# A change to a kernel

A Trainium2 kernel in raw Bass. Each change is traced through the code before it is run; then its result is given, and at the end why.

## The inputs

From the reference program:

~~~python
kernel_name = 'mk_seq_preln_d1_jaxref_r4_96f8ed'
_drawn_inputs = setup_inputs
def setup_inputs(seed: int=0):
    np.random.seed(seed)
    _w = jnp.asarray
    def _L0_attn_setup():
        import jax, jax.numpy as jnp
        import numpy as np
        B, T, D = (2, 512, 256)
        H = 16
        HD = D // H
        WINDOW = 128
        N_GLOBAL = 1
        SCALE = 1.0 / np.sqrt(HD)
        def _attend_mask(T):
            idx = jnp.arange(T)
            dist = jnp.abs(idx[:, None] - idx[None, :])
            attend = dist <= WINDOW
            glb = idx < N_GLOBAL
            attend = attend | glb[:, None] | glb[None, :]
            return attend
        key = jax.random.key(seed)
        ks = jax.random.split(key, 5)
        scale_w = 1.0 / np.sqrt(D)
        return {'x': jax.random.normal(ks[0], (B, T, D), dtype=jnp.float32), 'Wq': jax.random.normal(ks[1], (D, D), dtype=jnp.float32) * scale_w, 'Wk': jax.random.normal(ks[2], (D, D), dtype=jnp.float32) * scale_w, 'Wv': jax.random.normal(ks[3], (D, D), dtype=jnp.float32) * scale_w, 'Wo': jax.random.normal(ks[4], (D, D), dtype=jnp.float32) * scale_w}
    _L0_attn_in = _L0_attn_setup()
    def _L0_ffn_setup():
        import jax, jax.numpy as jnp
        import numpy as np
        def _bitlinear(x, w_latent):
            scale = jax.lax.stop_gradient(jnp.clip(jnp.mean(jnp.abs(w_latent), axis=1, keepdims=True), 1e-05, None))
            tern = jnp.clip(jnp.round(w_latent / scale), -1.0, 1.0)
            w = w_latent + jax.lax.stop_gradient(tern - w_latent)
            return x @ (w * scale).T
        key = jax.random.key(seed)
        ks = jax.random.split(key, 6)
        dim, hidden, rank = (256, 1024, 16)
        B, S = (4, 1024)
        x = jax.random.normal(ks[0], (B, S, dim), dtype=jnp.float32)
        w_fc = 0.02 * jax.random.normal(ks[1], (hidden, dim), dtype=jnp.float32)
        w_proj = 0.02 * jax.random.normal(ks[2], (dim, hidden), dtype=jnp.float32)
        u = 0.02 * jax.random.normal(ks[3], (hidden, rank), dtype=jnp.float32)
        v = 0.02 * jax.random.normal(ks[4], (rank, dim), dtype=jnp.float32)
        fast_b = jax.random.normal(ks[5], (rank, rank), dtype=jnp.float32)
        gate = jnp.float32(0.05)
        return {'x': x, 'fast_b': fast_b, 'w_fc': w_fc, 'w_proj': w_proj, 'u': u, 'v': v, 'gate': gate}
    _L0_ffn_in = _L0_ffn_setup()
    _d = {'L0_attn_x': _L0_attn_in['x'], 'L0_attn_Wq': _L0_attn_in['Wq'], 'L0_attn_Wk': _L0_attn_in['Wk'], 'L0_attn_Wv': _L0_attn_in['Wv'], 'L0_attn_Wo': _L0_attn_in['Wo'], 'L0_ffn_fast_b': _L0_ffn_in['fast_b'], 'L0_ffn_w_fc': _L0_ffn_in['w_fc'], 'L0_ffn_w_proj': _L0_ffn_in['w_proj'], 'L0_ffn_u': _L0_ffn_in['u'], 'L0_ffn_v': _L0_ffn_in['v'], 'L0_ffn_gate': _L0_ffn_in['gate']}
    _x0 = _d['L0_attn_x']
    _d['L0_attn_x'] = jax.random.normal(jax.random.fold_in(jax.random.key(seed), 1), (4, 2048, 256), dtype=_x0.dtype)
    del _x0
    return _d
def setup_inputs(seed=0):
    import zlib
    import numpy as np
    out = dict(_drawn_inputs(seed))
    spreads = {}
    factors = {'L0_ffn_fast_b': 8.0, 'L0_ffn_u': 8.0, 'L0_ffn_v': 8.0}
    for name, (base, spread) in spreads.items():
        noise = np.random.default_rng([zlib.crc32(name.encode()), seed]).standard_normal(out[name].shape)
        drawn = base * np.exp(spread * noise) if base else spread * noise
        out[name] = jnp.asarray(drawn.astype(out[name].dtype))
    for name, factor in factors.items():
        out[name] = (out[name] * factor).astype(out[name].dtype)
    return out
~~~

## The kernel

This version passes the check below. Parts that the changes do not touch are left out, as marked.

~~~python
from contextlib import ExitStack
import numpy as np
import concourse.bass as bass
from concourse import mybir
ACT = mybir.ActivationFunctionType
ALU = mybir.AluOpType
AX = mybir.AxisListType
F32 = mybir.dt.float32
F32R = mybir.dt.float32r
BF16 = mybir.dt.bfloat16
P = 128
B, T, D = 4, 2048, 256
H, HD = 16, 16
HID = 1024
RANK = 16
# ... lines 16 to 18 left out
GT = 512
TB = GT // P
G = N // GT
# ... lines 22 to 28 left out
DMA = 16
HIGH, MID, LOW = 0, 1, 2
# ... lines 31 to 35 left out
SHIFT_ROWS = 3
NQ = 4
UPG = H // NQ
UNITS = G * UPG
# ... lines 40 to 50 left out
        self.ring, self.turn = g % 4, g // 4
        self.batch, self.of_batch = g // GB, g % GB
def wait(eng, sem, value):
    if value > 0:
        eng.wait_ge(sem, value)
# ... lines 56 to 58 left out
def step(body, i):
# ... lines 60 to 65 left out
class Norm:
    def __init__(self, nc, ctx, name, outer=None, powers=0):
        self.powers = powers
        def sb(n, shape):
            return ctx.enter_context(nc.sbuf_tensor(f"{name}_{n}", shape, F32))
# ... lines 71 to 79 left out
        self.shift = sb("shift", [P, 2, TB])
        self.eps = sb("eps", [P, 1])
        self.s_step, self.s_sd, self.s_back, self.s_shift, self.s_scaled, self.s_power = (
            (outer or ctx).enter_context(nc.semaphore(f"{name}_{n}")) for n in ("step", "sd", "back", "shift", "scaled", "power"))
# ... lines 84 to 121 left out
    def rstd_power(self, v, q):
        ve = self.ve[:, q.par, :]
        for step, out in enumerate((self.r0[:], self.rs[:, q.par])):
            v.wait_ge(self.s_power, 4 * step + 2)
            v.tensor_tensor(self.t0[:], ve, self.r0[:], ALU.mult).then_inc(self.s_power, 1)
            v.wait_ge(self.s_power, 4 * step + 3)
            v.tensor_tensor(self.t0[:], self.t0[:], self.r0[:], ALU.mult).then_inc(self.s_power, 1)
            v.wait_ge(self.s_power, 4 * step + 4)
            v.tensor_scalar(self.t0[:], self.t0[:], -0.5, 1.5, ALU.mult, ALU.add).then_inc(self.s_power, 1)
            v.wait_ge(self.s_power, 4 * step + 5)
# ... lines 132 to 184 left out
def block_mask(pool, tile, groups, size, base, sem, value=1.0):
# ... lines 186 to 193 left out
    sem[1] = start + 3
def stage_project(nc, x, attn_w, q_dram, k_dram, va_dram, o_dram, weights, sh):
    NB, QR, VS = T // P, 32, VROW + VW
    with ExitStack() as ctx:
        def sb(name, shape, dt=F32):
            return ctx.enter_context(nc.sbuf_tensor(f"p_{name}", shape, dt))
        def sem(name):
            return ctx.enter_context(nc.semaphore(f"p_{name}"))
# ... lines 202 to 219 left out
        rest = sb("rest", [P, 2 * KT, GT])
        weights.begin_early(nc, ctx)
        ident = sb("ident", [P, P])
# ... lines 223 to 232 left out
        row, s_row = sh.row, sh.s_row0
# ... lines 234 to 241 left out
        s_w, s_id, s_ones, s_tile1 = [sem(f"weights_in{w}") for w in range(3)], sem("ident"), sem("ones"), sem("ones_tile")
# ... lines 243 to 248 left out
        s_high, s_rest, s_mid, s_low, s_vout = (
            sem("high"), sem("rest"), sem("mid"), sem("low"), sem("v_out"))
# ... lines 251 to 269 left out
        def _(sp):
# ... lines 271 to 312 left out
            sp.dma_start(o_dram[0:N:T, :], row[:].rearrange("b h e -> b (h e)")).then_inc(s_row, DMA)
        @block.gpsimd
        def _(pool):
# ... lines 316 to 337 left out
            def body(at):
                if q := at(LP):
                    for u in range(2 * KT):
                        pool.wait_ge(s_mid, q.g * 4 + u + 1)
                        pool.tensor_tensor(part_of(q, u, LOW), rest[:, u, :].rearrange("p (n e) -> p n e", e=P),
                                           part_of(q, u, MID), ALU.subtract).then_inc(s_low, 1)
# ... lines 344 to 366 left out
        def _(pe):
# ... lines 368 to 404 left out
            def body(at):
                def turn():
# ... lines 407 to 419 left out
                for u in range(2 * KT):
                    if u == KT + 1:
                        turn()
                    if q:
# ... lines 424 to 428 left out
                        wait(pe, s_rest, (q.g - 1) * 4 + u + 1)
# ... lines 430 to 448 left out
            pe.wait_ge(s_rest, G * 2 * KT)
# ... lines 450 to 453 left out
            pe.transpose(turn_bank[0:B * H, 0:P], m_tok[:], ident[:]).then_inc(s_rpe, 1)
# ... lines 455 to 468 left out
        def _(act):
# ... lines 470 to 478 left out
            def body(at):
# ... lines 480 to 486 left out
                def mid(u):
                    act.wait_ge(s_rest, q.g * 4 + u + 1)
                    act.activation(part_of(q, u, MID), rest[:, u, :].rearrange("p (n e) -> p n e", e=P), ACT.Copy
                                   ).then_inc(s_mid, 1)
                def v(b):
                    act.wait_ge(s_v, q.g * TB + b + 1)
                    act.activation(va[:, bass.ds(q.g * TB + b, 1), :].rearrange("p a (h e) -> p (a h) e", e=VW)
                                   [:, :, 0:HD],
                                   v_bank[b % 2][:, 0:D + H].rearrange("p (h e) -> p h e", e=HD),
                                   ACT.Copy).then_inc(s_vout, 1)
# ... lines 497 to 519 left out
                if t and t.g == 0:
                    act.wait_ge(s_wlo, 1)
                    act.activation(wq_t[:].rearrange("p k n -> p (k n)"), w_bank[0][:], ACT.Copy).then_inc(s_whi, 1)
                if t:
                    wait(act, s_v, (t.g - 2) * TB + TB)
                    for k in range(KT):
                        act.wait_ge(s_t, t.g * KT + k + 1)
                        act.activation(xt_hi[:, t.par, k, :], t_bank[k][:], ACT.Copy).then_inc(s_hi, 1)
# ... lines 528 to 554 left out
        def _(dve):
# ... lines 556 to 574 left out
            dve.tensor_scalar(x0n[:], x0[:], x0_mv[:, 0:1], x0_rs[:], ALU.subtract, ALU.mult).then_inc(s_x0v, 1)
# ... lines 576 to 585 left out
            def body(at):
# ... lines 587 to 590 left out
                def rest_of(u):
# ... lines 592 to 600 left out
                    ins.then_inc(s_rest, 1)
                if q and q.g == 0:
                    dve.wait_ge(s_whi, 4)
                    dve.tensor_tensor(wv_lo[:, 0, :, 0:D], w_bank[2][:].rearrange("p (k n) -> p k n", k=KT),
                                      wv_hi[:, 0, :, 0:D].bitcast(F32), ALU.subtract).then_inc(s_wlo, 1)
                    dve.wait_ge(s_chi, 1)
                    dve.tensor_tensor(wv_lo[:, :, :, D:D + H],
                                      c_bank[:, 0:KT * B * H].rearrange("p (k b h) -> p b k h", k=KT, b=B),
                                      wv_hi[:, :, :, D:D + H].bitcast(F32), ALU.subtract).then_inc(s_clo, 1)
                if q:
                    rest_of(0)
                if first:
                    dve.wait_ge(s_x[n.ring], (n.turn + 1) * DMA)
# ... lines 614 to 622 left out
                if t:
                    for k in range(KT):
                        dve.wait_ge(s_hi, t.g * KT + k + 1)
                        dve.tensor_tensor(xt_lo[:, t.par, k, :], t_bank[k][:],
                                          xt_hi[:, t.par, k, :].bitcast(F32), ALU.subtract).then_inc(s_lo, 1)
# ... lines 628 to 668 left out
            dve.tensor_scalar(m_diag[:], ident[0:B * H, 0:B * H], m_neg[:, 0:1], None, ALU.mult).then_inc(s_rv, 1)
# ... lines 670 to 685 left out
            dve.tensor_copy(row[:], total_bank[0:B, 0:VROW].rearrange("b (h e) -> b h e", h=H)[:, :, 0:HD]
                            ).then_inc(s_rv, 1)
class Unit:
    def __init__(self, n):
        self.n, self.i = n, n % UPB
        self.gi, self.hq, self.batch = self.i // UPG, n % UPG, n // UPB
        self.g, self.gpar = n // UPG, n // UPG % 2
        self.p0, self.q, self.upar, self.uhalf = n % P0_BUFS, n % Q_BUFS, n % 2, n // 2
        self.ghalf = self.g // 2
def march(body, lags):
    for i in range(UNITS + lags):
        body(lambda lag, i=i: Unit(i - lag) if 0 <= i - lag < UNITS else None)
SCORE_TILES = ((0, 0, 1, 0, 3), (0, 3, 4, 3, 1),
               (1, 0, 0, 0, 2), (1, 2, 3, 2, 2),
               (2, 0, -1, 0, 1), (2, 1, 2, 1, 3))
HEAD_COLS = 3 * GT
CUT_AHEAD, CUT_BEHIND, CUT_STEP = 0, 2, 3
SUM_ORDER = (1, -1, 2, 4, 0, 3)
# ... lines 704 to 718 stand in the diff
def in_group(gi, kb):
    return not (gi == 0 and kb == -1) and not (gi == GB - 1 and kb == TB)
class Weights:
    WORDS = 4 * KT * HID // 2 + 2 * KT * D + HID + 2 * KT * P + 2 * D + MH
    def __init__(self, nc, outer, wo, fast_b, w_fc, w_proj, u, v, gate):
        def sem(name):
            return outer.enter_context(nc.semaphore(f"w_{name}"))
        with ExitStack() as place:
            def sb(name, shape, dt=F32R):
                return place.enter_context(nc.sbuf_tensor(f"w_{name}", shape, dt))
# ... lines 729 to 742 left out
    def begin(self, nc, ctx, ident, ones, ring):
        def sb(name, shape, dt=F32):
            return ctx.enter_context(nc.sbuf_tensor(f"z_{name}", shape, dt))
        self.nc, self.ident, self.ones, self.ring = nc, ident, ones, ring
# ... lines 747 to 757 left out
        self.ident, self.ring = ident, ring
# ... lines 759 to 834 left out
    def dve_low(self, dve):
# ... lines 836 to 849 left out
        dve.tensor_tensor(self.v_t[:, :, 0, 32:32 + RANK], self.v_low[:],
                          self.v_t[:, :, 0, 0:RANK].bitcast(F32), ALU.subtract).then_inc(self.s_lo, 1)
        dve.wait_ge(self.s_pc, 1)
        dve.tensor_tensor(self.wo_lo[:].rearrange("p k n -> p (k n)"), self.ring[0][:],
                          self.wo_hi[:].bitcast(F32).rearrange("p k n -> p (k n)"), ALU.subtract).then_inc(self.s_lo, 1)
# ... lines 855 to 899 left out
    def act_wo(self, act):
        act.wait_ge(self.s_pt, 1)
        act.activation(self.wo_hi[:].rearrange("p k n -> p (k n)"), self.ring[0][:], ACT.Copy).then_inc(self.s_pc, 1)
    def act_w1(self, act, n):
        k, c = n // 2, n % 2 * GT
        act.wait_ge(self.s_pt, 3 + n)
        act.activation(self.w1_t[:, k, c:c + GT], self.ring[(2 + n) % 4][:], ACT.Copy).then_inc(self.s_pc, 1)
    def act_u(self, act, n):
        act.wait_ge(self.s_pt, 7 + n)
        act.activation(self.u_t[:, n * GT:(n + 1) * GT], self.ring[2 + n][:], ACT.Copy).then_inc(self.s_pc, 1)
# ... lines 910 to 914 left out
    def act_mag(self, act):
        act.wait_ge(self.s_pt, 13)
        act.activation(self.mag_row[:], self.ring[0][:], ACT.Copy).then_inc(self.s_pc, 1)
class Shared:
    def __init__(self, nc, outer, ctx, row, band, weights_words):
        def sb(name, shape, dt=F32):
            return ctx.enter_context(nc.sbuf_tensor(f"e_{name}", shape, dt))
        def sem(name):
            return outer.enter_context(nc.semaphore(f"e_{name}"))
        self.nc, self.row, self.band = nc, row, band
        with ExitStack() as place:
            def over(name, shape, dt=F32):
                return place.enter_context(nc.sbuf_tensor(f"f_{name}", shape, dt))
# ... lines 928 to 950 left out
        self.ident = sb("ident", [P, P])
# ... lines 952 to 960 left out
        psum = ctx.enter_context(nc.psum_tensor("e_psum", [P, 8, GT], F32))
        self.banks = [psum[:, i, :] for i in range(8)]
        self.score = [psum[:, 0:2, :].rearrange("p a n -> p (a n)"), psum[:, 2, :]]
        self.sum_bank, self.turn = self.banks[4], [self.banks[i] for i in (3, 5, 6, 7)]
        self.s_score, self.s_exp, self.s_sum, self.s_sumout, self.s_s_read, self.s_tile_read = (
            sem("score"), sem("exp"), sem("sum"), sem("sum_out"), sem("s_read"), sem("tile_read"))
# ... lines 967 to 969 left out
        self.s_band, self.s_zero, self.s_ones = sem("band"), sem("zero"), [sem(f"ones{q}") for q in range(UPG)]
    def keep(self, nc, ctx):
        ctx.enter_context(nc.sbuf_tensor("e_place", [P, self.words], F32))
    LOADS = 1 + len(SINGLES[0])
    @staticmethod
    def chunks_of(u):
        if u.gi == GB - 1:
            return [(u.batch + 1, 0)] if u.batch + 1 < B else []
        return [(u.batch, c) for c in ((0, 1) if u.n < UPG else (u.gi + 1,))]
    def load_unit(self, sp, u, q_dram, k_dram):
        landed = self.s_load[u.q]
        m, i = u.hq // 2, u.hq % 2
        places = [(1, k_dram[b * GB + c:b * GB + c + 1, i, :, :, :, m], self.kt[u.hq][:, :, c * KGT:(c + 1) * KGT])
                  for b, c in self.chunks_of(u)]
        places += [(0, q_dram[u.g:u.g + 1, i, :, :, :, m], self.qw[u.q])]
        for which, src, dst in places:
            src = src.rearrange("a d s h t -> (a d) s h t")
            sp.dma_start(dst[0:PARTS * HD], src.rearrange("d s h t -> (d s) h t")).then_inc(landed, DMA)
            for n, part in enumerate(SINGLES[which]):
                sp.dma_start(dst[(PARTS + n) * HD:(PARTS + n + 1) * HD], src[:, PLACE[which][part]]
                             ).then_inc(landed, DMA)
    def loaded(self, u):
# ... lines 992 to 1000 stand in the diff
    def pool_band(self, pool):
        band = self.band
        pool.memset(band[:], 0.0).then_inc(self.s_band, 1)
        pool.wait_ge(self.s_band, 1)
        for cols, sign in ((slice(1, KPITCH), 1), (slice(2 * KPITCH + 1, WINDOW), -1)):
            ins = pool.affine_select(out=band[:, cols], in_=band[:, cols], compare_op=ALU.is_ge, fill=NEG,
                                     base=0, pattern=[[sign, P]], channel_multiplier=-sign)
# ... lines 1008 to 1013 left out
    def pe_sums_turned(self, pe, u):
        pe.wait_ge(self.s_sumout, u.n + 1)
        for t in range(TB):
            ins = pe.transpose(self.turned_bank(u)[:, t * P:t * P + P],
                               self.sums[:, u.upar, t * P:t * P + P], self.ident[:])
        ins.then_inc(self.s_s, 1)
    def act_sums_read(self, act, u):
# ... lines 1021 to 1023 left out
        act.activation(self.turned[:, u.upar],
                       self.turned_bank(u).rearrange("p (t h e) -> p t h e", t=TB, h=NQ)
                       [:, :, :, 0:VW], ACT.Copy).then_inc(self.s_s_read, 1)
    def dve_denominators(self, dve, u):
        dve.wait_ge(self.s_den, u.n + 1)
        dve.reciprocal(self.rden[:, u.upar], self.den[:, u.upar]).then_inc(self.s_rden, 1)
def stage_attend(nc, outer, block, q_dram, k_dram, va_dram, o_dram, sh, weights, feed):
    with ExitStack() as ctx:
        def sb(name, shape, dt=F32):
            return ctx.enter_context(nc.sbuf_tensor(f"a_{name}", shape, dt))
        def sem(name):
            return outer.enter_context(nc.semaphore(f"a_{name}"))
        kt, qw, ident, sums, turned, p0, t0, den, rden, num, ob = (
            sh.kt, sh.qw, sh.ident, sh.sums, sh.turned, sh.p0, sh.t0, sh.den, sh.rden, sh.num, sh.ob)
        vw = sb("v", [P, 2, TB + 2, VROW])
        v0 = sb("v0", [P, VROW])
# ... lines 1040 to 1049 stand in the diff
        s_init, s_ident, s_gate0 = sem("init"), sem("ident"), sem("gate0")
# ... lines 1051 to 1057 stand in the diff
        s_high, s_rest, s_mid, s_low = sem("m_high"), sem("m_rest"), sem("m_mid"), sem("m_low")
        s_d0, s_p0 = sem("d0"), sem("p0")
        s_cut = sem("cut")
        s_t0, s_gate = sem("t0"), sem("gate")
        s_o = sh.s_o
        def stored(u):
            return (u.batch * (3, 2)[u.gpar] + (0, 0, 2, 1)[u.gi]) * DMA
# ... lines 1065 to 1068 left out
            return (1 if gi == 0 else 0), (TB + 1 if gi == GB - 1 else TB + 2)
        @block.sync
        def _(sp):
            def body(at):
                if u := at(L_SHIFT):
                    if u.n < Q_BUFS:
                        sp.wait_ge(s_zero, u.n + 1)
# ... lines 1076 to 1083 stand in the diff
                    sp.dma_start(vw[:, u.gpar, lo:hi, :],
                                 va_dram[bass.ds(u.g * GT + (lo - 1) * P, (hi - lo) * P), :]
                                 .rearrange("(w p) n -> p w n", p=P)).then_inc(s_v[u.gpar], DMA)
                if (u := at(L_SHIFT)) and u.gi == 0:
                    wait(sp, s_t0, u.n - UPG + 1)
                    cols = slice(u.hq * NQ * VW, (u.hq + 1) * NQ * VW)
                    sp.dma_start(v0[:, cols], va_dram[bass.ds(u.batch * T, 1), cols].to_broadcast((P, NQ * VW))
                                 ).then_inc(s_v0[u.hq], DMA)
                if (u := at(0)) and u.n >= PRELOADED:
                    wait(sp, s_score, (u.n - Q_BUFS) * CHUNKS + CHUNKS)
                    sh.load_unit(sp, u, q_dram, k_dram)
                if (u := at(L_SHIFT)) and u.n == UNITS - 2:
                    sp.wait_ge(sh.s_row0, DMA)
                    feed.load_o(sp, Group(0))
                if (u := at(L_SHIFT)) and u.n == UNITS - 1:
                    feed.load_x(sp, Group(0))
                if (u := at(L_OUT)) and u.hq == UPG - 1 and u.n < UNITS - 1:
                    sp.wait_ge(s_o, u.n + 1)
                    dst = o_dram[bass.ds(u.g * GT, GT), :].rearrange("(t p) d -> p t d", p=P)
                    if u.gi == 0:
                        sp.dma_start(dst[1:P, 0], ob[1:P, u.gpar, 0]).then_inc(s_out[u.gpar], DMA)
                        sp.dma_start(dst[:, 1:TB], ob[:, u.gpar, 1:TB]).then_inc(s_out[u.gpar], DMA)
                    else:
                        sp.dma_start(dst, ob[:, u.gpar]).then_inc(s_out[u.gpar], DMA)
            march(body, L_OUT)
        @block.gpsimd
        def _(pool):
            identity(pool, ident[:], s_ident)
# ... lines 1112 to 1116 left out
            for q in range(1, UPG):
                sh.ones_filled(pool, q)
            for q in range(1, UPG):
                pool.wait_ge(s_ones[q], 1)
            def cut(u, half, side):
# ... lines 1122 to 1124 left out
                blocks = pe_w[:, u.upar].rearrange("p (a c q) -> p a c q", a=2, q=P)[:, half, first::CUT_STEP, :]
# ... lines 1126 to 1128 left out
            def body(at):
                um, us, uo = at(L_SHIFT), at(L_SCORE), at(L_OUT)
                if um:
                    pool.wait_ge(s_mid, um.n + 1)
                    pool.tensor_tensor(shift[:, um.upar, LOW, :], rest[:], shift[:, um.upar, MID, :], ALU.subtract
                                       ).then_inc(s_low, 1)
                    pool.wait_ge(s_tile_read, um.n * TILES + TILES)
# ... lines 1136 to 1142 stand in the diff
                    pool.tensor_tensor(den[:, uo.upar], turned[:, uo.upar, :, :, HD],
                                       p0[:, uo.p0].rearrange("p h t -> p t h"), ALU.add).then_inc(s_den, 1)
                if us:
                    pool.wait_ge(s_p0, us.n + 1)
                    if us.gi == 0:
                        pool.tensor_tensor(p0[:, us.p0], p0[:, us.p0], gate0[:], ALU.mult).then_inc(s_gate, 1)
                        pool.wait_ge(s_gate, us.batch * UPG + us.hq + 1)
                        pool.wait_ge(s_v0[us.hq], (us.batch + 1) * DMA)
                    wait(pool, s_num, us.n - 2)
                    values = v0[:, us.hq * NQ * VW:(us.hq + 1) * NQ * VW].rearrange("p (h e) -> p h e", h=NQ)
                    pool.tensor_tensor(
                        t0[:, us.n % 3], values[:, :, 0:HD].unsqueeze(1).broadcast_to([P, TB, NQ, HD]),
                        p0[:, us.p0].rearrange("p h t -> p t h").unsqueeze(3).broadcast_to([P, TB, NQ, HD]),
                        ALU.mult).then_inc(s_t0, 1)
                if uo:
                    pool.tensor_tensor(num[:, uo.upar], turned[:, uo.upar, :, :, 0:HD], t0[:, uo.n % 3], ALU.add
                                       ).then_inc(s_num, 1)
                if us:
                    if us.n == UNITS - 1:
                        feed.norm.power(pool, Group(0))
                    cut(us, 0, 0)
                if uo:
                    pool.wait_ge(s_num, uo.n + 1)
                    pool.wait_ge(s_rden, uo.n + 1)
                    if uo.hq == 0:
                        wait(pool, s_out[uo.gpar], stored(uo))
                    o = ob[:, uo.gpar].rearrange("p t (h e) -> p t h e", e=HD)[:, :, uo.hq * NQ:(uo.hq + 1) * NQ, :]
                    pool.tensor_tensor(o, num[:, uo.upar], rden[:, uo.upar].unsqueeze(3).broadcast_to([P, TB, NQ, HD]),
                                       ALU.mult).then_inc(s_o, 1)
                if us:
                    cut(us, 0, 1)
                    cut(us, 1, 0)
                    cut(us, 1, 1)
            march(body, L_OUT)
# ... lines 1177 to 1209 stand in the diff
                    if not ux:
                        return
                    if j == 0:
                        pe.wait_ge(s_load[ux.q], sh.loaded(ux))
                    bank_read(TURN_OF_TILE[j])
                    t, h = divmod(j, NQ)
                    start, lo, hi = keys_of(ux.gi, t)
                    pe.matmul(sh.tile_bank(ux, j)[:, lo:hi],
                              qw[ux.q][0:SLOT_ROWS, h, t * P:t * P + P],
                              kt[ux.hq][0:SLOT_ROWS, h, start + lo:start + hi], start=True, stop=True
                              ).then_inc(s_tile, 1)
                def score_bank(n):
                    if not us:
                        return
                    h, third = divmod(n, 3)
                    if n == 0:
                        if us.n == 0:
# ... lines 1227 to 1233 stand in the diff
                        wait(pe, s_exp, us.n * CHUNKS + 2 * h)
                    tiles = [x for x in SCORE_TILES if x[0] == third and in_group(us.gi, x[2])]
                    for _, col, kb, qb, m in tiles:
                        k0 = (us.gi * TB + kb) * KPITCH + 1
                        c0 = third % 2 * GT + col * P
                        ins = pe.matmul(
                            score[third // 2][:, c0:c0 + m * P],
                            kt[us.hq][:, h, k0:k0 + P],
                            qw[us.q][:, h, qb * P:(qb + m) * P], start=True, stop=True)
                    if third >= 1:
                        ins.then_inc(s_score, 1)
                def sum_block(o):
                    if not up:
                        return
                    kb = SUM_ORDER[o]
                    if o == 0:
                        pe.wait_ge(s_cut, up.n * 4 + 4)
                        wait(pe, s_sumout, up.n)
                        if up.hq == 0:
                            pe.wait_ge(s_v[up.gpar], (up.ghalf + 1) * DMA)
                    if in_group(up.gi, kb):
                        third, col, _, qb, m = [x for x in SCORE_TILES if x[2] == kb][0]
                        for j in range(NQ):
                            c0 = j * HEAD_COLS + third * GT + col * P
                            h = up.hq * NQ + j
                            ins = pe.matmul(sum_bank[32 * j:32 * j + VW, qb * P:(qb + m) * P],
                                            vw[:, up.gpar, kb + 1, h * VW:h * VW + VW],
                                            pe_w[:, up.upar, c0:c0 + m * P], start=(o == 0),
# ... lines 1262 to 1264 left out
                for j in range(TILES):
                    max_tile(j)
                    if ux and ux.n == 0 and j in (1, 3):
                        pe.wait_ge(s_ident, 2)
                        weights.pe_w1(pe, 2 + j // 2)
                    if ux and ux.n == 0 and j in (5, 7):
                        weights.pe_u(pe, j // 2 - 2)
                    if ux and ux.n == 0 and j in (9, 11, 13, 15):
                        weights.pe_w2(pe, j // 2 - 4)
                    if ux and ux.n == 1 and j == 3:
                        weights.pe_mag(pe)
                    for kind, n in AFTER_TILE[j]:
                        if kind == "score":
# ... lines 1278 to 1285 stand in the diff
                        feed.pe_turn_o(pe, Group(0))
                    if us and us.n == UNITS - 2 and j == TILES - 1:
                        feed.pe_attention(pe, Group(0))
                    if us and us.n == UNITS - 1 and j == TILES - 1:
                        feed.pe_turn_o(pe, Group(1))
                    if up and up.n == UNITS - 1 and j == TILES - 1:
                        feed.pe_turn_norm(pe, Group(0))
                        feed.pe_attention(pe, Group(1))
            march(body, L_OUT - 1)
        @block.scalar
        def _(act):
            act.wait_ge(s_ident, 2)
            act.activation(kt[0][SLOT_ROWS:P].bitcast(F32).rearrange("p h t -> p (h t)"),
                           ident[SLOT_ROWS:P, 0:1].broadcast_to([P - SLOT_ROWS, NQ * KROW // 2]), ACT.Copy,
# ... lines 1300 to 1304 left out
            for n in range(4):
                weights.act_w2(act, n)
            def body(at):
                us, um, uo = at(L_SCORE), at(L_SHIFT), at(L_OUT)
                if uo:
                    act.wait_ge(s_sum, uo.n + 1)
                    wait(act, s_s, uo.n - 1)
# ... lines 1312 to 1319 stand in the diff
                for c in range(CHUNKS):
                    if us:
                        act.wait_ge(s_score, us.n * CHUNKS + c + 1)
                        if c == 0:
                            wait(act, s_sum, us.n - 1)
                        lo, hi = (c // 2 * HEAD_COLS + x for x in CHUNK_COLS[c % 2])
                        act.activation(pe_w[:, us.upar, lo:hi], score[c % 2][:], ACT.Exp).then_inc(s_exp, 1)
                    if uo and c == 0 and uo.n < UNITS - 1:
                        sh.act_sums_read(act, uo)
                    if um and c == 0:
                        act.wait_ge(s_rest, um.n + 1)
                        act.activation(shift[:, um.upar, MID, :], rest[:], ACT.Copy).then_inc(s_mid, 1)
                    if um and c == 5:
                        act.wait_ge(s_d0, um.n + 1)
                        wait(act, s_den, um.n + 1 - P0_BUFS)
                        act.activation(p0[:, um.p0].rearrange("p h t -> p (h t)"), d0[:, um.upar, :], ACT.Exp
                                       ).then_inc(s_p0, 1)
                if uo and uo.n == UNITS - 2:
                    feed.act_norm_high(act, Group(0))
                if um and um.n == 0:
                    weights.act_mag(act)
                    act.wait_ge(weights.s_pc, weights.COPIES)
                    for bank in (score[0], score[1], sum_bank):
                        act.activation(bank[:], ident[:, 0:1].broadcast_to(list(bank.shape)), ACT.Copy, scale=0.0
                                       ).then_inc(s_init, 1)
# ... lines 1345 to 1358 stand in the diff
                        t, h = divmod(j, NQ)
                        start, lo, hi = keys_of(ux.gi, t)
                        bank, c = sh.tile_bank(ux, j), h * TB + t
                        if j == 0:
                            wait(dve, s_d0, ux.n - 1)
                        dve.wait_ge(s_tile, ux.n * TILES + j + 1)
                        dve.tensor_tensor_reduce(
                            out=masked[:, ux.upar, h, t:t + hi - lo], in0=bank[:, lo:hi],
                            in1=band[:, lo:hi], scale=1.0, scalar=NEG, op0=ALU.add, op1=ALU.max,
                            accum_out=mx[:, ux.hq, c:c + 1]).then_inc(s_tile_read, 1)
                    if um and um.n == UNITS - 1 and j == 4:
                        feed.dve_o_high(dve, Group(0))
                        feed.dve_o_low(dve, Group(0))
                    if uo and uo.n == UNITS - 3 and j == 4:
                        feed.dve_x1(dve, Group(0))
                        feed.dve_front(dve, Group(0))
                    if uo and j == 11:
                        sh.dve_denominators(dve, uo)
                if uo and uo.n == UNITS - 3:
# ... lines 1378 to 1381 left out
                if uo and uo.n == UNITS - 2:
                    feed.dve_x1(dve, Group(1))
            march(body, L_OUT - 1)
class Feed:
    def __init__(self, nc, ctx, x, o_dram, sh, weights, out):
        def sem(name):
            return ctx.enter_context(nc.semaphore(f"f_{name}"))
        self.sh, self.w = sh, weights
# ... lines 1390 to 1410 left out
    def load_o(self, sp, q):
        sh = self.sh
        if q.g == 0:
            sp.wait_ge(sh.s_score, (UNITS - 3) * CHUNKS)
# ... lines 1415 to 1424 left out
    def load_x(self, sp, q):
        if q.g == 0:
            sp.wait_ge(self.sh.s_score, (UNITS - 2) * CHUNKS)
        wait(sp, self.s_out[q.ring], q.turn * DMA)
        sp.dma_start(self.sh.x_rows[:, q.ring], self.x_v[q.g]).then_inc(self.s_xin[q.ring], DMA)
    def store_attention(self, sp):
        sh = self.sh
        sp.wait_ge(sh.s_o, UNITS)
# ... lines 1433 to 1442 left out
    def pe_turn_o(self, pe, q, z=None):
        pe.wait_ge(self.s_oin[q.par], (q.half + 1) * DMA)
        if q.g == 0:
            pe.wait_ge(self.sh.s_tile_read, UNITS * TILES)
# ... lines 1447 to 1467 left out
    def pe_attention(self, pe, q):
        w, sh = self.w, self.sh
        pe.wait_ge(self.s_otc, q.g * KT + KT)
        if q.g == 1:
            pe.wait_ge(sh.s_exp, UNITS * CHUNKS)
        for c in range(2):
            wait(pe, self.s_x1, (q.g - 1) * 2 + c + 1)
            for t in range(2):
                part = slice((2 * c + t) * P, (2 * c + t + 1) * P)
# ... lines 1477 to 1481 left out
        w, sh = self.w, self.sh
# ... lines 1483 to 1498 left out
    def pe_output(self, pe, q, j, halves=(0, 1)):
        sh = self.sh
        pe.wait_ge(self.s_r2lo, q.g * MH + j + 1)
        if q.g == 0 and j == 0:
            pe.wait_ge(sh.s_sumout, UNITS)
            pe.wait_ge(sh.s_s_read, UNITS)
        for c in halves:
            if j == 0:
                wait(pe, self.s_yc, (q.g - 1) * 2 + c + 1)
            for t in range(2):
                part, y = slice((2 * c + t) * P, (2 * c + t + 1) * P), self.y_bank[c][:, t * D:t * D + D]
# ... lines 1510 to 1517 left out
    def act_o_high(self, act, q):
        for k in range(KT):
            act.wait_ge(self.s_ot, q.g * KT + k + 1)
            wait(act, self.s_a, (q.g - 1) * 2 + 2)
            act.activation(self.sh.ot_hi[:, k, :], self.t_bank[k][:], ACT.Copy).then_inc(self.s_oth, 1)
    def act_norm_high(self, act, q):
        for k in range(KT):
            act.wait_ge(self.s_xt, q.g * KT + k + 1)
            wait(act, self.s_h, (q.g - 2) * MH + MH)
            act.activation(self.sh.xt_hi[:, q.par, k, :], self.t_bank[k][:], ACT.Copy).then_inc(self.s_hi, 1)
    def act_z_high(self, act, q):
        act.wait_ge(self.s_z, q.g + 1)
        wait(act, self.s_h, q.g * MH)
        act.activation(self.sh.zs[:], self.t_bank[0][:], ACT.Copy).then_inc(self.s_zhi, 1)
    def act_squares(self, act, q, j):
        sh = self.sh
# ... lines 1534 to 1541 left out
        sh = self.sh
# ... lines 1543 to 1549 left out
    def dve_o_low(self, dve, q):
        for k in range(KT):
            dve.wait_ge(self.s_oth, q.g * KT + k + 1)
            dve.tensor_tensor(self.sh.ot_lo[:, k, :], self.t_bank[k][:], self.sh.ot_hi[:, k, :].bitcast(F32),
                              ALU.subtract).then_inc(self.s_otc, 1)
    def dve_x1(self, dve, q):
        dve.wait_ge(self.s_xin[q.ring], (q.turn + 1) * DMA)
# ... lines 1557 to 1566 left out
    def dve_norm_low(self, dve, q):
        for k in range(KT):
            dve.wait_ge(self.s_hi, q.g * KT + k + 1)
            dve.tensor_tensor(self.sh.xt_lo[:, q.par, k, :], self.t_bank[k][:],
                              self.sh.xt_hi[:, q.par, k, :].bitcast(F32), ALU.subtract).then_inc(self.s_lo, 1)
    def dve_z_low(self, dve, q):
        part = slice(2 * 32, 2 * 32 + RANK)
# ... lines 1574 to 1577 left out
        sh = self.sh
# ... lines 1579 to 1602 left out
    sh, norm = feed.sh, feed.norm
# ... lines 1604 to 1714 left out
def layer(nc, x, wq, wk, wv, wo, fast_b, w_fc, w_proj, u, v, gate, out):
# ... lines 1716 to 1718 left out
    o_dram = nc.dram_tensor("attention", [N, D], F32, kind="Internal").ap()
    with ExitStack() as outer:
        row = outer.enter_context(nc.sbuf_tensor("row", [B, H, HD], F32))
# ... lines 1722 to 1748 left out
~~~

## The check

Each version is built for the chip and then run in the instruction-level simulator with its race detector on. The run must end, and the outputs must be finite and agree with the reference within bounds. A version can fail by a data race, a semaphore race, a deadlock, NaN or inf, wrong values, a read of memory that it has not written, or a refusal by the build. The simulator fills memory that was never written with NaN and refuses most reads of bytes that still belong to an earlier tile. The race detector takes semaphore waits and drains, with what follows from them, as order. Queue order serves between TensorE's matmuls and transposes, except in the row-tile case below; on another engine it does not order a compute instruction's write after an earlier compute instruction's read, whatever the distance. It also counts as data races, when nothing orders them, two engines on one PSUM bank and 32-partition quadrant, reads included; two matmuls from different row tiles of one tiling mode into one bank and quadrant; and two Pool instructions in which different Q7 cores both read or both write the same 16 partitions, the cores being counted from each operand's start partition. A wait on an engine's compute instruction covers its earlier compute instructions. Most reads of SBUF or PSUM bytes last written under another tensor's name are refused, padding included.

## Change 1, to the kernel above

~~~diff
--- before.py
+++ after.py
@@ -704,15 +704,17 @@
 CHUNK_COLS = ((0, 2 * GT), (2 * GT, HEAD_COLS))
 CHUNKS = 2 * NQ
 TILES = NQ * TB
-TURN_OF_M, TURN_OF_S, TURN_BANKS = 1, 4, 4
-TURN_OF_TILE = tuple(j + (j >= TURN_OF_M) + (j >= TURN_OF_S - 1) for j in range(TILES))
+SUB = 32
+QUADS = P // SUB
+TURN_OF_S, TURN_BANKS = 3, 4
+TURN_OF_TILE = tuple(j + (j >= TURN_OF_S) for j in range(TILES))
 TILE_OF_TURN = {k: j for j, k in enumerate(TURN_OF_TILE)}
-TURNS = TILES + 2
+TURNS = TILES + 1
 MASKED = TB - 1 + WINDOW
 L_MAX, L_SHIFT, L_SCORE, L_SUM, L_OUT = 2, 3, 4, 5, 6
 TILE_STEPS = UNITS + L_MAX
 AFTER_TILE = (
-    (("M", 0), ("score", 0), ("score", 1)), (), (("S", 0),), (("score", 2),),
+    (("score", 0), ("score", 1)), (), (("S", 0),), (("score", 2),),
     (("score", 3),), (("score", 4),), (), (("sum", 0), ("score", 5)),
     (), (), (("score", 6), ("score", 7)), (("score", 8), ("sum", 1), ("sum", 2)),
     (("score", 9),), (("score", 10), ("score", 11)), (), (("sum", 3), ("sum", 4), ("sum", 5)))
@@ -992,9 +994,6 @@
         return sum(self.LOADS * (1 + len(self.chunks_of(Unit(n)))) for n in range(u.q, u.n + 1, Q_BUFS)) * DMA
     def tile_bank(self, u, j):
         return self.turn[(TURNS * (u.n + L_MAX) + TURN_OF_TILE[j]) % TURN_BANKS]
-    def maxima_bank(self, u):
-        step = u.n + L_SHIFT
-        return self.turn[(TURNS * step + TURN_OF_M) % TURN_BANKS if step < TILE_STEPS else TURN_BANKS - 1]
     def turned_bank(self, u):
         step = u.n + L_OUT
         return self.turn[(TURNS * step + TURN_OF_S) % TURN_BANKS if step < TILE_STEPS else TURN_BANKS - 1]
@@ -1040,10 +1039,10 @@
         band = sh.band
         gate0 = sb("gate0", [P, NQ, TB])
         masked = sb("masked", [P, 2, NQ, MASKED])
-        mx = sb("max", [P, UPG, TILES])
+        mx, mt = sb("max", [P, UPG, SUB]), sb("max_turned", [P, SUB])
         d0 = sb("d0", [P, 2, TILES])
-        rest = sb("neg_rest", [TILES, P])
-        shift = sb("shift", [TILES, 2, SHIFT_ROWS, P], BF16)
+        rest = sb("neg_rest", [P, SUB])
+        shift = sb("shift", [P, 2, SHIFT_ROWS, SUB], BF16)
         pe_w = sb("weights", [P, 2, NQ * HEAD_COLS])
         score, sum_bank = sh.score, sh.sum_bank
         weights.move(ident, sh.banks[0:3] + [sum_bank])
@@ -1051,7 +1050,7 @@
         s_zero, s_ones, s_load = sh.s_zero, sh.s_ones, sh.s_load
         s_v, s_v0 = [sem("v_in0"), sem("v_in1")], [sem(f"v0_in{q}") for q in range(UPG)]
         s_row = [sem("row0"), sem("row1")]
-        s_tile, s_m = sem("tile"), sem("m")
+        s_tile, s_mx, s_m = sem("tile"), sem("max_zero"), sem("m")
         s_tile_read, s_s_read, s_score, s_exp, s_sum, s_sumout, s_out = (
             sh.s_tile_read, sh.s_s_read, sh.s_score, sh.s_exp, sh.s_sum, sh.s_sumout, sh.s_out)
         s_s, s_den, s_rden, s_num = sh.s_s, sh.s_den, sh.s_rden, sh.s_num
@@ -1076,8 +1075,9 @@
                     for part, ready in ((HIGH, s_high), (MID, s_mid), (LOW, s_low)):
                         sp.wait_ge(ready, u.n + 1)
                         row = qw[u.q][SLOT_ROWS + part:SLOT_ROWS + part + 1, :, :]
-                        sp.dma_start(row.rearrange("s h (t q) -> s (h t) q", q=P),
-                                     shift[:, u.upar, part, :]).then_inc(s_row[u.upar], DMA)
+                        for j in range(QUADS):
+                            dst = row.rearrange("s h (t j r) -> s (h t) j r", t=TB, r=SUB)[:, :, j]
+                            sp.dma_start(dst, shift[j * SUB:j * SUB + TILES, u.upar, part, :]).then_inc(s_row[u.upar], DMA)
                 if (u := at(L_SHIFT)) and u.hq == 0:
                     wait(sp, s_sum, u.n - UPG)
                     lo, hi = window(u.gi)
@@ -1136,7 +1136,7 @@
                     wait(pool, s_p0, um.n - 1)
                     pool.tensor_tensor(d0[:, um.upar, :].rearrange("p (h t) -> p h t", h=NQ),
                                        masked[:, um.upar, :, 0:TB],
-                                       mx[:, um.hq, :].rearrange("p (h t) -> p h t", h=NQ), ALU.subtract
+                                       mx[:, um.hq, 0:TILES].rearrange("p (h t) -> p h t", h=NQ), ALU.subtract
                                        ).then_inc(s_d0, 1)
                 if uo:
                     pool.wait_ge(s_s_read, uo.n + 1)
@@ -1177,33 +1177,23 @@
         @block.tensor
         def _(pe):
             def body(at):
-                um, ux, us, up, uo = at(L_SHIFT), at(L_MAX), at(L_SCORE), at(L_SUM), at(L_OUT)
+                ux, us, up, uo = at(L_MAX), at(L_SCORE), at(L_SUM), at(L_OUT)
                 def bank_read(k):
                     step = ux.n + L_MAX
                     before = step * TURNS + k - TURN_BANKS
                     while before >= 0:
                         step, k = divmod(before, TURNS)
-                        if k == TURN_OF_M and step >= L_SHIFT:
-                            return pe.wait_ge(s_rest, step - L_SHIFT + 1)
                         if k == TURN_OF_S and step >= L_OUT:
                             return pe.wait_ge(s_s_read, step - L_OUT + 1)
                         if k in TILE_OF_TURN and step >= L_MAX:
                             return pe.wait_ge(s_tile_read, (step - L_MAX) * TILES + TILE_OF_TURN[k] + 1)
                         before -= TURN_BANKS
-                def maxima_turned():
-                    if um:
-                        pe.wait_ge(s_tile_read, um.n * TILES + TILES)
-                        if ux:
-                            bank_read(TURN_OF_M)
-                        else:
-                            pe.wait_ge(s_s_read, um.n + L_SHIFT - L_OUT)
-                        pe.transpose(sh.maxima_bank(um)[0:TILES, 0:P], mx[:, um.hq, :], ident[:]).then_inc(s_m, 1)
                 def sums_turned():
                     if uo:
                         if ux:
                             bank_read(TURN_OF_S)
                         else:
-                            pe.wait_ge(s_rest, UNITS)
+                            pe.wait_ge(s_tile_read, UNITS * TILES)
                             pe.wait_ge(s_s_read, uo.n)
                         sh.pe_sums_turned(pe, uo)
                 def max_tile(j):
@@ -1227,7 +1217,7 @@
                             pe.wait_ge(s_init, 3)
                         if us.n < UPG:
                             pe.wait_ge(s_ones[us.hq], 1)
-                        pe.wait_ge(s_row[us.upar], (us.uhalf + 1) * DMA * SHIFT_ROWS)
+                        pe.wait_ge(s_row[us.upar], (us.uhalf + 1) * DMA * SHIFT_ROWS * QUADS)
                     if third == 0:
                         wait(pe, s_exp, us.n * CHUNKS + 2 * h - 1)
                     if third == 2:
@@ -1278,8 +1268,6 @@
                             score_bank(n)
                         elif kind == "sum":
                             sum_block(n)
-                        elif kind == "M":
-                            maxima_turned()
                         else:
                             sums_turned()
                     if us and us.n == UNITS - 2 and j == 2:
@@ -1312,8 +1300,8 @@
                     act.activation(sums[:, uo.upar, :], sum_bank[:], ACT.Copy).then_inc(s_sumout, 1)
                 if um:
                     act.wait_ge(s_m, um.n + 1)
-                    wait(act, s_row[um.upar], um.uhalf * DMA * SHIFT_ROWS)
-                    act.activation(shift[:, um.upar, HIGH, :], sh.maxima_bank(um)[0:TILES, 0:P], ACT.Copy,
+                    wait(act, s_row[um.upar], um.uhalf * DMA * SHIFT_ROWS * QUADS)
+                    act.activation(shift[:, um.upar, HIGH, :], mt[:], ACT.Copy,
                                    scale=-1.0).then_inc(s_high, 1)
                 if uo and uo.n == UNITS - 2:
                     feed.act_o_high(act, Group(1))
@@ -1345,14 +1333,20 @@
             march(body, L_OUT)
         @block.vector
         def _(dve):
+            dve.memset(mx[:], 0.0).then_inc(s_mx, 1)
+            dve.wait_ge(s_mx, 1)
             dve.wait_ge(sh.s_band, 2)
             def body(at):
                 ux, um, uo = at(L_MAX), at(L_SHIFT), at(L_OUT)
+                if um:
+                    dve.wait_ge(s_tile_read, um.n * TILES + TILES)
+                    wait(dve, s_rest, um.n)
+                    dve.transpose(mt[:], mx[:, um.hq, :]).then_inc(s_m, 1)
                 for j in range(TILES):
                     if um and j == 1:
                         dve.wait_ge(s_high, um.n + 1)
                         wait(dve, s_low, um.n)
-                        dve.scalar_tensor_tensor(out=rest[:], in0=sh.maxima_bank(um)[0:TILES, 0:P], scalar=-1.0,
+                        dve.scalar_tensor_tensor(out=rest[:], in0=mt[:], scalar=-1.0,
                                                  in1=shift[:, um.upar, HIGH, :], op0=ALU.mult, op1=ALU.subtract
                                                  ).then_inc(s_rest, 1)
                     if ux:
~~~

### Trace

1. The hunks, in order.
- Constants: `SUB = 32`, `QUADS = 4`, `TURN_OF_S = 3`, `TURNS = TILES + 1` = 17, new `TURN_OF_TILE`; `("M", 0)` leaves `AFTER_TILE`.
- `maxima_bank` removed.
- `mx` grows to [128, 4, 32]; new `mt` [128, 32]; `rest` becomes [128, 32], `shift` [128, 2, 3, 32] bf16.
- New semaphore `s_mx`.
- SP: each shift row goes to `qw` in four DMAs on `s_row`.
- Pool: `d0` reads `mx[:, um.hq, 0:TILES]`.
- PE: `maxima_turned` and the `s_rest` branch of `bank_read` removed; tail of `sums_turned` waits on `s_tile_read`.
- PE: `s_row` target times `QUADS`; the "M" dispatch removed.
- ACT: `s_row` target times `QUADS`; HIGH is copied from `mt`.
- DVE: memset of `mx`, `dve.transpose(mt, mx[:, hq])` on `s_m`, `rest` computed from `mt`.

2. Constants. N is left out; B·T = 8192 gives G = 16, UPG = 4, UNITS = 64, TB = 4, TILES = 16, TILE_STEPS = 66. `TURN_OF_TILE` = 0, 1, 2, 4, 5, …, 16; turn 3 belongs to S. S is issued after tile 2 (`AFTER_TILE[2]`), so issue order follows turn order.

3. Layout of the transpose. The Trainium skill (VectorE: DVE Perf Modes) states that the DVE transposes 32×32 blocks independently. So `mt[32j + c, r] = mx[32j + r, hq, c]`, with c = h·4 + t and query partition 32j + r. The DMA source `shift[32j : 32j+16, upar, part, :]` is [16, 32]. The destination splits a head's 512 columns as `(t j r)` = 4·4·32, the column being t·128 + 32j + r, the same query. The values land where the old single DMA put them.

4. Is the destination the intended shape? After the rearrange it is [1, 16, 4, 32]; `[:, :, j]` leaves [1, 16, 32], one partition, 16 runs of 32 bf16, against a source of 512 elements. The grouping `(h t)` has strides 512 and 128 with t of size 4, so it merges. No later dim steps a partition, and the four destinations are disjoint.

5. Unwritten bytes. `accum_out` writes only columns 0 to 15 of `mx`, while the transpose reads 0 to 31. `dve.memset(mx[:], 0.0)` writes all under the name `max`, and `dve.wait_ge(s_mx, 1)` orders it before the first reduce and transpose. `mt` is written whole by the transpose. `shift` HIGH, MID, LOW and `rest` are written on all 128 partitions from `mt`; rows 16 to 31 of each quadrant hold zeros. No NaN enters.

6. Is the memset ordered after the earlier owner of those bytes? It is the first DVE instruction of this stage and has no wait ahead of it. The bytes of `a_max` may have belonged to `stage_project` tensors. The block boundary in `layer` is left out (lines 1722 to 1748), as are the pool's first lines; the printed lines show no other access to these bytes, so no race can be named from them.

7. `mt`, one buffer, unit n. Writer: transpose after `s_tile_read >= 16n + 16` (all maxima of n finished) and `s_rest >= n`. For n = 0 the second wait is skipped. For n = 1, `s_rest >= 1` means rest(0) finished reading `mt`; rest(0) itself waited `s_high >= 1`, so ACT's copy of `mt` for unit 0 is covered too. ACT reads after `s_m >= n + 1`. The DVE's rest(n) reads `mt` after `s_high >= n + 1`, which follows `s_m >= n + 1`. Unit 63 in step 66 waits 1024 and 63, both produced earlier in DVE order. Both hazards close.

8. `mx[:, hq]` rewritten by unit n + 4 against the transpose of n. At `j == 0` the reduce waits `s_d0 >= n + 3`, d0 of unit n + 2. Pool ran LOW(n + 2) before that behind `s_mid >= n + 3`, which chains through `s_rest`, `s_high` and `s_m` to transpose(n + 2), and that covers transpose(n). Pool's own read of `mx` is covered by the same `s_d0` wait. DVE and Pool both reading SBUF is no conflict.

9. `s_row` counts. Each unit posts 3·4·16 = 192 on `s_row[upar]`. PE waits (uhalf + 1)·192: 192 for units 0 and 1, 384 for unit 2, 6144 for unit 63, up from 1536. The Trainium skill does not say what range a semaphore holds. Can the next unit's DMAs fill the count? Unit n + 2's DMAs wait `s_high >= n + 3`, and that HIGH copy waits `s_row >= uhalf·192` for n + 2, the full total through unit n. Every wait is therefore on a complete total with nothing later in flight. The same wait orders the overwrite of `shift[:, upar]` after the DMAs that read it; MID and LOW follow HIGH through `s_rest` and `s_mid`.

10. PSUM ring with 17 turns. Step 2, tile 0: turn 34, bank index 2; `before` = 30 is step 1, unused, and the loop runs down to no wait. Step 2, tile 3 (k = 4): `before` = 34, tile 0, waits `s_tile_read >= 1`. Step 10, S: turn 173, index 1; `before` = 169 = step 9, k = 16, tile 15, waits 7·16 + 16 = 128. Step 10, k = 7: `before` is S of step 10, waits `s_s_read >= 5`, which ACT posts at c == 0 of step 10.

11. The tail. Step 65 starts at turn 1105, index 1; index 3 serves k = 2, 6, 10, 14, all tiles; S took index 0. Step 66 (uo.n = 60) uses index 3 after `s_tile_read >= 1024` and `s_s_read >= 60`. Steps 67 and 68 wait 61 and 62. `pe_turn_o` already waits `s_tile_read >= 1024`; the removed maxima reads only lessen PSUM traffic.

12. Waits lost with `maxima_turned`. PE no longer waits `s_tile_read >= 16(um.n + 1)` after tile 0, nor `s_rest`. Score(n) still waits on `s_row`, which follows `s_m`, hence all tile reads of n and the `s_load` wait of step n + 2. In step 2 there was no `um`, so weight transposes there are unchanged; `pe_mag` in step 3 has its own lines left out. `ident` for S: PE waited `s_ident >= 2` in step 2.

13. Deadlock? Step s: the DVE transpose needs only step s − 1 work of DVE. ACT's HIGH needs `s_m` and older DMAs, after `s_sum` from PE's step s − 1. DVE at j = 1 needs `s_high` after its tile 0, which PE issues first. PE's scores of step s need the `s_row` DMAs of step s − 1, which need LOW from Pool and MID from ACT at c == 0 of step s − 1. No cycle forms.

14. Legality and space. The transpose is fp32 SBUF to SBUF, [128, 32], both dims multiples of 32. `scalar_tensor_tensor` now has two SBUF inputs, both starting at partition 0. Per partition `mx` +256 B, `mt` +128 B, `rest` −384 B, `shift` 1536 → 384 B: a net shrink of 1152 B.

15. Weighing. No fault follows from the printed lines. The riskiest new access is the transpose's write of the single `mt` against ACT's and DVE's earlier reads, closed by `wait(dve, s_rest, um.n)`; the padding read is closed by the memset and `s_mx`. What remains open is the unseen stage boundary ahead of the memset and the build's handling of the transpose and strided DMA. The version is expected to pass.

Verdict before the run: it passes the check (chance of passing: 77 in 100).

### Result

The version passed the check. It also gave the right result on a Trainium2 chip.

## Why change 1 passed

A near version failed with a data race:

~~~text
PsumBankConflict: PSUM bank conflict (core 0): PE WRITE(e_psum) and the earlier DVE READ(e_psum) both use PSUM bank 7, partitions 0-31, and nothing orders them: the earlier instruction is DVE instruction #2626 and engine PE is only synchronized with DVE instructions through #2622.
[cut]
~~~

From that version to this one:

~~~diff
--- before.py
+++ after.py
@@ -1194,4 +1194,5 @@
                             bank_read(TURN_OF_S)
                         else:
+                            pe.wait_ge(s_tile_read, UNITS * TILES)
                             pe.wait_ge(s_s_read, uo.n)
                         sh.pe_sums_turned(pe, uo)
~~~

The weakest place was PSUM bank 7, `turn[3]`. From step 66 (`TILE_STEPS`) on, `turned_bank` sends every sums transpose there. In step 65 (turns 1105 to 1121) that bank holds tiles 2, 5, 9 and 13 of unit 63, which DVE reads with `tensor_tensor_reduce`. In step 66 `ux` is gone, so `bank_read` is not called. The old code ordered PE after those reads twice: `maxima_turned` waited `s_tile_read >= 1024` and the tail waited `s_rest >= UNITS`. The change removes both and puts `pe.wait_ge(s_tile_read, UNITS * TILES)` in their place.

Without that line PE's last wait on a DVE tile read is `bank_read` for tile 15 of step 65, `s_tile_read >= 1020` (tile 11). `s_s_read >= 60` brings no later DVE work. The read of tile 13 in bank 7 is then unordered against the transpose's write. This matches the message: PE WRITE against an earlier DVE READ on bank 7, partitions 0-31, with PE synchronized only through #2622. #2626 is likely tile 13's reduce; the message does not name it.

The rule comes from the message and from the Trainium skill (PSUM — Partial Sum Buffer): two engines on one bank and quadrant need an order between them, here a semaphore wait, or, if they access it at the same time, the chip raises a collision and reads can be wrong. The near version on a chip: not run.

The trace in hindsight. Step 11 decided it: it found bank index 3 serving k = 2, 6, 10, 14 in step 65 and closed the step 66 write with `s_tile_read >= 1024`. Step 15 ranked the single `mt` as the riskiest access, while the near version shows the tail write into bank 7 is where a missing wait breaks it. Steps 2, 6 and 12 rested on left-out lines (N, the stage boundary before the memset, `pe_mag`). The pass settles the memset's ordering in the race detector and the build's acceptance of `dve.transpose` and the strided DMA; the chip run gave the right result with `s_row` reaching 6144.

To carry over. When a change removes a PE step from a rotating ring of PSUM banks, list the waits that went with it and check the tail trips, where the ring's usual wait is skipped and a fixed bank is used: the first write there needs a wait on the last reader of that bank.
